# A change to a kernel

A Trainium2 kernel in raw Bass. Each change is traced through the code before it is run; then its result is given, and at the end why.

## The inputs

From the reference program:

~~~python
kernel_name = 'mk_macaron_d1_jaxref_r8_e97e4c'
~~~

The reference program's inputs, by name, type and shape:

~~~text
L0_attn_x: float32 [4, 256, 256]
L0_attn_Wq: float32 [256, 256]
L0_attn_Wk: float32 [256, 16]
L0_attn_Wv: float32 [256, 16]
L0_attn_Wo: float32 [256, 256]
L0_attn_bo: float32 [256]
L0_ffn_gate_weight: float32 [32, 256]
L0_ffn_gate_up_proj: float32 [32, 192, 256]
L0_ffn_down_proj: float32 [32, 256, 96]
L0_ffn_similarity: float32 [32, 32]
~~~

## The kernel

This version passes the check below. Parts that the changes do not touch are left out, as marked.

~~~python
import concourse.bass as bass
from concourse import mybir
from contextlib import ExitStack
P = 128
B, T, C = 4, 256, 256
NT = B * T // P
BT = T // P
KC = C // P
E, F = 32, 96
TOP, PRIM = 8, 4
SEC = TOP - PRIM
H, D = 16, 16
HB = P // D
EG = 4
G = E // EG
GC = EG * 2 * F
HC = GC // 2
FC = EG * F // P
RB = GC // P
STEPS = RB // 2 + FC
BIG = -1.0e30
EPS = 1e-5
HP = H // 2
HG = 4
VC = 3 * D + 1
SHIFT = 8.0
SMS = H // 4 + H // 2
MOVES = 3 * (H // HB)
PHASE = G * BT
ALL = 2 * B * PHASE
GU_BANKS = 3
JOBS_OF = {"GW": 1, "LNc": 1, "R1a": 1, "R1t": 1, "R2a": 1, "R2b0": 1, "R2b1": 1, "QK": 2, "SMT": 1,
           "OU1": 1, "OU2": 1, "PREP": 1} | {f"PS{w}": 2 for w in range(HP)} | {f"SM{m}": 1 for m in range(SMS)}
SPLIT = ("GW", "LNc", "QK", "PREP", "SMT")
PARTS = 4
LN = (("LNa", 0), ("LNb", 3), ("LNc", 6))
ROUTE = (("R1a", 9), ("R1t", 12), ("R1b", 15), ("R1c", 18), ("R2a", 21), ("R2b0", 24), ("R2b1", 25), ("R2c", 27), ("R2d", 30))
SM_AT, SM_EVERY, PS_AT = 22, 2, 57
ATTEND = ((("QK", 10),) + tuple((f"SM{m}", SM_AT + SM_EVERY * m) for m in range(SMS)) + (("SMT", SM_AT + SM_EVERY * SMS),)
          + tuple((f"PV{w}", PS_AT + PARTS * (w + 1)) for w in range(HP)) + tuple((f"PS{w}", PS_AT + PARTS * w) for w in range(HP))
          + tuple((f"OUn{i}", PS_AT + PARTS * 2 * (i + 1)) for i in range(H // HG))
          + (("OU1", PS_AT + PARTS * HP + 2), ("OU2", PS_AT + PARTS * HP + 5)))
AGAIN = PS_AT + PARTS * HP + 8
FIRST_ROUTER = {1: 4, 2: 36, 3: 92}
PREP_PARTS = (0, 1, 3)
def make_schedule():
    before = [("LNa", 0), ("GW", 0), ("LNb", 0), ("LNc", 0), ("R1a", 0), ("R1t", 0), ("R1b", 0), ("PREP", 0),
              ("R1c", 0), ("R2a", 0), ("R2b0", 0), ("R2b1", 0), ("PREP", 1), ("R2c", 0), ("PREP", 2), ("R2d", 0)]
    after = {0: [("PREP", 3), ("PREP", 4)], 1: [("PREP", 5)]}
    for b, start in FIRST_ROUTER.items():
        for name, off in LN + ROUTE:
            after.setdefault(start + off, []).append((name, b))
    for b in range(B):
        start = PARTS * (PHASE * (b + 1) + 2) - 1
        for name, off in LN:
            after.setdefault(start + off, []).append((name, B + b))
            after.setdefault(start + AGAIN + off, []).append((name, 2 * B + b))
        for name, off in ATTEND:
            after.setdefault(start + off, []).append((name, b))
        for name, off in ROUTE:
            after.setdefault(start + AGAIN + off, []).append((name, B + b))
    per_slot = len(PREP_PARTS)
    for m in range(STEPS * (G - 1)):
        after.setdefault(PARTS * (m // per_slot) + PREP_PARTS[m % per_slot], []).append(("PREP", STEPS + m))
    return before, after
BEFORE, AFTER = make_schedule()
TANH_SLOTS = {part // PARTS for part in AFTER for name, _ in AFTER[part] if name[0:2] == "PS"}
PLAIN = (max(AFTER) // PARTS // BT + 1) * BT
ORDER = BEFORE + [step for part in sorted(AFTER) for step in AFTER[part]]
def buffer_users(names):
    users = [step for step in ORDER if step[0] in names]
    return dict(zip(users[1:], users))
WORK_BEFORE = buffer_users(("LNb", "LNc", "QK", "R2b0", "R2b1", "R2d", "OU1", "OU2"))
for partner, name in (("LNb", "LNc"), ("OU1", "OU2")):
    assert all(before[0] == partner for step, before in WORK_BEFORE.items() if step[0] == name)
for chain in (("LNa", "LNb", "LNc"), ("R1a", "R1t", "R1b", "R1c", "R2a", "R2b0", "R2b1", "R2c", "R2d")):
    assert all(before[0] == chain[chain.index(step[0]) - 1] for step, before in buffer_users(chain).items())
def number_jobs():
    job, copy, seq, jobs, copies, seen = {}, {}, {}, 0, 0, {}
    for step in ORDER:
        for i in range(JOBS_OF.get(step[0], 0)):
            job[step, i] = jobs
            jobs += 1
        if step[0] in SPLIT:
            copy[step] = copies
            copies += 1
        seq[step] = seen.get(step[0], 0)
        seen[step[0]] = seq[step] + 1
    return job, copy, seq
JOB, COPY, SEQ = number_jobs()
def phase_of(u):
    return u // PHASE % B, u % PHASE // BT, u % BT
def macaron(nc, x_in, wq, wk, wv, wo, bo, gate_w, gate_up, down, sim, out):
    f32, f32r, u32 = mybir.dt.float32, mybir.dt.float32r, mybir.dt.uint32
    bf16, f16 = mybir.dt.bfloat16, mybir.dt.float16
    ALU, ACT, AX = mybir.AluOpType, mybir.ActivationFunctionType, mybir.AxisListType.X
# ... lines 97 to 100 left out
    q_dram = nc.dram_tensor("q_dram", (B, 2, P, H // HB, T), f32, kind="Internal").ap()
    with ExitStack() as ctx:
        def sb(name, shape, dt, stack=ctx):
            return stack.enter_context(nc.sbuf_tensor(name, shape, dt))
        def sem(name):
            return ctx.enter_context(nc.semaphore(name))
        x = sb("x", [P, NT, C], f32)
        xt_hi = sb("xt_hi", [P, KC, B * T], f32r)
        xt_lo = sb("xt_lo", [P, KC, B * T], f32r)
# ... lines 110 to 116 left out
        cw = sb("cw", [P, NT, E], f32)
        with ExitStack() as first_phase:
            raw_gu = sb("raw_gu", [P, RB, C], f32, first_phase)
            raw_d = sb("raw_d", [P, KC, EG, F], f32, first_phase)
        qs = sb("qs", [P, H, T], f32r)
        probs = sb("probs", [P, 3 * T], f32)
        p_hi, p_lo = sb("p_hi", [P, 3 * T], f16), sb("p_lo", [P, 3 * T], f16)
        work = sb("work", [P, 2, 2 * T], f32)
        xn = work[:, 0, :].rearrange("p (i c) -> p i c", i=BT)
        attn_t, prod = xn, work[:, 0, :]
        q_hi, q_lo = work[:, 0, :].bitcast(f32r), work[:, 1, :].bitcast(f32r)
        wq_hi, wq_lo = sb("wq_hi", [P, KC, C], f32r), sb("wq_lo", [P, KC, C], f32r)
        wk_hi, wk_lo = sb("wk_hi", [P, KC, 7 * D], f32r), sb("wk_lo", [P, KC, 7 * D], f32r)
        wv_hi, wv_lo = sb("wv_hi", [P, KC, D], f32r), sb("wv_lo", [P, KC, D], f32r)
        wo_sb = sb("wo_sb", [P, KC, C], f32)
        rows_ = sb("rows_", [33, C + P], f32)
        neg_hi = rows_[0:H, 0:T].bitcast(f32r)
        bo_row, ones_row = rows_[32:33, 0:C], rows_[32:33, C:C + P]
        ks = sb("ks", [P, T], f32r)
        v_raw = sb("v_raw", [P, BT, D], f32)
        v3 = sb("v3", [P, 2, BT, VC], bf16)
        neg_max = sb("neg_max", [P, BT, H], f32)
        attn = sb("attn", [P, BT, C], f32)
        neg_lo = attn[0:H, 0, 0:T].bitcast(f32r)
        rsum, summed = sb("rsum", [P, BT, HG], f32), sb("summed", [P, BT, HG, D], f32)
        ident = sb("ident", [P, P], f32)
        ident_b = sb("ident_b", [P, P], bf16)
        hide_q = sb("hide_q", [P, P], bf16)
        hide_k = sb("hide_k", [P, P], bf16)
        iota = sb("iota", [P, E], f32)
# ... lines 147 to 163 left out
        def bank(name):
            return ctx.enter_context(nc.psum_tensor(name, [P, 512], f32))
        gu_banks = [bank(f"gu{i}") for i in range(GU_BANKS)]
        tr_bank, dn_bank, pv_bank = bank("tr"), bank("dn"), bank("pv")
        job_banks = [bank("job0"), bank("job1")]
        gu_banks.append(job_banks[0])
        pv = pv_bank[:, 0:BT * HG * VC].rearrange("p (i h d) -> p i h d", i=BT, h=HG)
        x_loaded = [sem(f"x_loaded{b}") for b in range(B)]
        gate_loaded, sim_loaded = sem("gate_loaded"), sem("sim_loaded")
        raw_loaded, wo_loaded = sem("raw_loaded"), sem("wo_loaded")
        gu_loaded, d_loaded = sem("gu_loaded"), sem("d_loaded")
        q_out, q_moved, max_moved, out_stored = sem("q_out"), sem("q_moved"), sem("max_moved"), sem("out_stored")
        pool_chain, sim_cleared = sem("pool_chain"), sem("sim_cleared")
        ident_ready, consts_ready, attn_w_ready = sem("ident_ready"), sem("consts_ready"), sem("attn_w_ready")
        dve_chain = sem("dve_chain")
        job_filled = sem("job_filled")
        job_copied = sem("job_copied")
        job_drained = [sem("job_drained0"), sem("job_drained1")]
        var_ready, rstd_ready, xn_ready = sem("var_ready"), sem("rstd_ready"), sem("xn_ready")
        router_exp, onehot_ready, cw_ready = sem("router_exp"), sem("onehot_ready"), sem("cw_ready")
        p_hi_ready, p_ready, v_ready = sem("p_hi_ready"), sem("p_ready"), sem("v_ready")
        probs_used, pv_read = sem("probs_used"), sem("pv_read")
        gu_done, gate_done = sem("gu_done"), sem("gate_done")
        h_ready = sem("h_ready")
        tr_done, ht_hi_ready, ht_ready = sem("tr_done"), sem("ht_hi_ready"), sem("ht_ready")
        dn_done, x_added = sem("dn_done"), sem("x_added")
        block = ctx.enter_context(nc.Block())
        def base(b):
            return 64 * (b % 2)
        def filled(eng, step, i=0):
            eng.wait_ge(job_filled, JOB[step, i] + 1)
        def drained(eng, step, i=0):
            j = JOB[step, i]
            eng.wait_ge(job_drained[j % 2], j // 2 + 1)
        def job_bank(step, i=0):
            return job_banks[JOB[step, i] % 2][:, :]
        def drained_sem(step, i=0):
            return job_drained[JOB[step, i] % 2]
        def prep_parts(s, bank_):
            if s < RB // 2:
                return [(raw_gu[:, 2 * s + r, k * P:(k + 1) * P], bank_[:, (k * 2 + r) * P:(k * 2 + r + 1) * P])
                        for k in range(KC) for r in range(2)]
            j = s - RB // 2
            flat = raw_d[:, :, :, :].rearrange("p k e f -> p k (e f)")
            return [(flat[:, k, j * P:(j + 1) * P], bank_[:, k * P:(k + 1) * P]) for k in range(KC)]
        def prep_out(w_gu, w_d, s, bank_):
            g, s = s // STEPS, s % STEPS
            if s < RB // 2:
                return (w_gu[:, g, :, 2 * s * P:2 * (s + 1) * P],
                        bank_[:, 0:4 * P].rearrange("p (k n) -> p k n", k=KC))
            return w_d[:, g, s - RB // 2, :], bank_[:, 0:KC * P]
        def sm_chunk(m):
            return (0, 4 * m, 4, P) if m < H // 4 else (1, 2 * (m - H // 4), 2, T)
        def work_free(eng, me):
            prev = WORK_BEFORE.get(me)
            if prev is None:
                return
            name, n = prev
            if name in ("LNc", "OU2"):
                filled(eng, prev)
            elif name in ("R2b0", "R2b1"):
                drained(eng, prev)
            elif name == "R2d":
                eng.wait_ge(cw_ready, n + 1)
            elif name == "QK":
                eng.wait_ge(q_out, 32 * (n + 1))
        def walk(part, step, plain_group, last):
            def slot(u, loop):
                for q in range(PARTS):
                    part(q, u, *phase_of(u), loop)
                    for name, n in AFTER.get(PARTS * u + q, ()):
                        step(name, n)
# ... lines 236 to 250 left out
        def _(sp):
            for b in range(B):
                sp.dma_start(x[:, BT * b:BT * (b + 1), :], x_rows[:, BT * b:BT * (b + 1), :]).then_inc(x_loaded[b], 16)
                if b == 0:
                    sp.wait_ge(sim_cleared, 1)
                    for n in range(SEC):
                        sp.dma_start(sim_bd[n * E:(n + 1) * E, n * E:(n + 1) * E], sim).then_inc(sim_loaded, 16)
                    sp.dma_start(raw_gu[:], gate_up_rows[0]).then_inc(gu_loaded, 16)
                    for k in range(KC):
                        sp.dma_start(raw_d[:, k], down_rows[0, k]).then_inc(d_loaded, 16)
            sp.dma_start(bo_row, bo.rearrange("(a c) -> a c", a=1)).then_inc(wo_loaded, 16)
            sp.dma_start(wo_sb[:], wo.rearrange("(k p) n -> p k n", p=P)).then_inc(wo_loaded, 16)
            sp.dma_start(probs[:, 0:KC * C].rearrange("p (k n) -> p k n", k=KC),
                         wq.rearrange("(k p) n -> p k n", p=P)).then_inc(raw_loaded, 16)
            raw_kv = probs[:, KC * C:KC * (C + 2 * D)].rearrange("p (k n) -> p k n", k=KC)
            sp.dma_start(raw_kv[:, :, 0:D], wk.rearrange("(k p) n -> p k n", p=P)).then_inc(raw_loaded, 16)
            sp.dma_start(raw_kv[:, :, D:2 * D], wv.rearrange("(k p) n -> p k n", p=P)).then_inc(raw_loaded, 16)
            for g in range(1, G):
                filled(sp, ("PREP", (g - 1) * STEPS + RB // 2 - 1))
                sp.dma_start(raw_gu[:], gate_up_rows[g]).then_inc(gu_loaded, 16)
                filled(sp, ("PREP", g * STEPS - 1))
                for k in range(KC):
                    sp.dma_start(raw_d[:, k], down_rows[g, k]).then_inc(d_loaded, 16)
            for b in range(B):
                drained(sp, ("QK", b), 0)
                if b == 0:
                    filled(sp, ("PREP", G * STEPS - 1))
                if b >= 2:
                    sp.wait_ge(probs_used, HP * (b - 1))
                for m, part in enumerate((q_hi, q_lo)):
                    sp.dma_start(q_dram[b, m].rearrange("p a t -> p (a t)"), part.bitcast(f32)).then_inc(q_out, 16)
                sp.wait_ge(q_out, 32 * (b + 1))
                for row, m in ((0, 0), (D, 1), (2 * D, 0)):
                    for blk in range(H // HB):
                        sp.dma_start(qs[base(b) + row:base(b) + row + D, blk * HB:(blk + 1) * HB, :].bitcast(f32),
                                     q_dram[b, m, :, blk, :].rearrange("(h d) t -> d h t", d=D)).then_inc(q_moved, 16)
                drained(sp, ("SMT", b))
                for m, part in enumerate((neg_hi, neg_lo)):
                    row = base(b) + 3 * D + m
                    sp.dma_start(qs[row:row + 1, :, :].bitcast(f32), part.bitcast(f32)).then_inc(max_moved, 16)
            for t in range(NT):
                b, i = t // BT, t % BT
                sp.wait_ge(x_added, PHASE * (B + b + 1) - BT + i + 1)
                sp.dma_start(out_rows[:, t, :], x[:, t, :]).then_inc(out_stored, 16)
            sp.wait_ge(out_stored, 16 * NT)
        @block.gpsimd
        def _(pool):
            steps = [0]
            def link(ins):
                steps[0] += 1
                ins.then_inc(pool_chain, 1)
                pool.wait_ge(pool_chain, steps[0])
            def rsqrt(n):
                pool.wait_ge(var_ready, n + 1)
                nc.gpsimd.tensor_tensor(rstd[:], var_eps[:], minus_half[:], ALU.pow).then_inc(rstd_ready, 1)
            nc.gpsimd.memset(sim_bd[:], 0.0).then_inc(sim_cleared, 1)
            link(nc.gpsimd.memset(ident[:], 0.0))
            link(nc.gpsimd.memset(minus_half[:], -0.5))
            link(nc.gpsimd.affine_select(out=ident[:], in_=ident[:], compare_op=ALU.not_equal, fill=1.0,
                                         base=0, pattern=[[-1, P]], channel_multiplier=1))
            nc.gpsimd.tensor_copy(ident_b[:], ident[:]).then_inc(ident_ready, 1)
            link(nc.gpsimd.iota(iota[:], pattern=[[1, E]], base=0, channel_multiplier=0,
                                allow_small_or_imprecise_dtypes=True))
# ... lines 314 to 316 left out
            rsqrt(0)
            pool.wait_ge(sim_loaded, 16 * SEC)
            nc.gpsimd.affine_select(out=sim_bd[:], in_=sim_bd[:], compare_op=ALU.not_equal, fill=1.0,
                                    base=0, pattern=[[-1, P]], channel_multiplier=1).then_inc(consts_ready, 1)
            link(nc.gpsimd.memset(hide_q[:], 0.0))
            link(nc.gpsimd.affine_select(out=hide_q[:], in_=hide_q[:], compare_op=ALU.is_ge, fill=BIG,
                                         base=0, pattern=[[1, P]], channel_multiplier=-1))
            link(nc.gpsimd.memset(hide_k[:], 0.0))
            link(nc.gpsimd.affine_select(out=hide_k[:], in_=hide_k[:], compare_op=ALU.is_ge, fill=BIG,
                                         base=0, pattern=[[-1, P]], channel_multiplier=1))
            link(nc.gpsimd.memset(v3[:, :, :, 3 * D:VC], 1.0))
            link(nc.gpsimd.memset(ks[32:64, :].bitcast(f32), 1.0))
            link(nc.gpsimd.memset(ks[96:128, :].bitcast(f32), 1.0))
            pool.wait_ge(raw_loaded, 16 * 3)
            link(nc.gpsimd.memset(wk_hi[:].bitcast(f32), 0.0))
            link(nc.gpsimd.memset(wk_lo[:].bitcast(f32), 0.0))
            raw = probs[:, 0:KC * C].rearrange("p (k n) -> p k n", k=KC)
            raw_kv = probs[:, KC * C:KC * (C + 2 * D)].rearrange("p (k n) -> p k n", k=KC)
            link(nc.gpsimd.tensor_copy(wq_hi[:], raw))
            link(nc.gpsimd.tensor_tensor(wq_lo[:], raw, wq_hi[:].bitcast(f32), ALU.subtract))
            link(nc.gpsimd.tensor_copy(wv_hi[:], raw_kv[:, :, D:2 * D]))
            link(nc.gpsimd.tensor_tensor(wv_lo[:], raw_kv[:, :, D:2 * D], wv_hi[:].bitcast(f32), ALU.subtract))
            for n in (0, 1, 2, 4, 5, 6):
                cols = slice(n * D, (n + 1) * D)
                link(nc.gpsimd.tensor_copy(wk_hi[:, :, cols], raw_kv[:, :, 0:D]))
                last = nc.gpsimd.tensor_tensor(wk_lo[:, :, cols], raw_kv[:, :, 0:D],
                                               wk_hi[:, :, cols].bitcast(f32), ALU.subtract)
                if n == 6:
                    last.then_inc(attn_w_ready, 1)
                else:
                    link(last)
            def split_v(n):
                drained(pool, ("QK", n), 1)
                if n >= 2:
                    pool.wait_ge(probs_used, HP * (n - 1))
                a, b, c = (v3[:, n % 2, :, m * D:(m + 1) * D] for m in range(3))
                link(nc.gpsimd.tensor_copy(a, v_raw[:]))
                link(nc.gpsimd.tensor_tensor(v_raw[:], v_raw[:], a, ALU.subtract))
                link(nc.gpsimd.tensor_copy(b, v_raw[:]))
                nc.gpsimd.tensor_tensor(c, v_raw[:], b, ALU.subtract).then_inc(v_ready, 1)
            def rest_of_probs(m):
                pool.wait_ge(p_hi_ready, m + 1)
                if m >= 1:
                    pool.wait_ge(probs_used, m)
                nc.gpsimd.tensor_tensor(p_lo[:], probs[:], p_hi[:], ALU.subtract).then_inc(p_ready, 1)
            for name, n in ORDER[1:]:
                if name == "LNa":
                    rsqrt(SEQ[name, n])
                elif name[0:2] == "PS":
                    rest_of_probs(HP * n + int(name[2:]))
                elif name == "QK":
                    split_v(n)
        @block.scalar
        def _(act):
            def copy(out_, in_, scale=1.0):
                return nc.scalar.activation(out_, in_, ACT.Copy, scale=scale)
            act.dma_start(attn[0:E, 0, :], gate_w).then_inc(gate_loaded, 16)
            def step(name, n):
                me = (name, n)
                if name == "PREP":
                    filled(act, me)
                    o, i = prep_out(wgu_hi, wd_hi, n, job_bank(me))
                    copy(o, i).then_inc(job_copied, 1)
                elif name == "GW":
                    filled(act, me)
                    copy(gw_hi[:].rearrange("p k e -> p (k e)"), job_bank(me)[:, 0:KC * E]).then_inc(job_copied, 1)
                elif name == "LNc":
                    filled(act, me)
                    cols = slice(T * (n % B), T * (n % B + 1))
                    copy(xt_hi[:, :, cols], job_bank(me).rearrange("p (k n) -> p k n", k=KC)).then_inc(job_copied, 1)
                elif name == "R1a":
                    filled(act, me)
                    if n >= 1:
                        filled(act, ("R2b1", n - 1))
                    copy(logits_t, job_bank(me)[0:E, 0:T]).then_inc(drained_sem(me), 1)
                elif name == "R1t":
                    drained(act, me)
                    nc.scalar.activation(pr[:], pr[:], ACT.Exp).then_inc(router_exp, 1)
                elif name == "R2a":
                    filled(act, me)
                    copy(onehot_t[:], job_bank(me)[:, 0:P].bitcast(bf16).rearrange("p (i n) -> p i n", i=BT))\
                        .then_inc(drained_sem(me), 1)
                elif name == "QK":
                    filled(act, me, 0)
                    work_free(act, me)
                    copy(q_hi, job_bank(me, 0), scale=D ** -0.5).then_inc(job_copied, 1)
                elif name == "SMT":
                    filled(act, me)
                    if n >= 1:
                        act.wait_ge(max_moved, 32 * n)
                    nc.scalar.activation(neg_hi, job_bank(me)[0:H, 0:T], ACT.Copy, bias=SHIFT).then_inc(job_copied, 1)
                elif name[0:2] == "PS":
                    w = int(name[2:])
                    if n == 0 and w == 0:
                        act.wait_ge(attn_w_ready, 1)
                    for half, (lo, hi) in enumerate(((0, 2 * T), (2 * T, 3 * T))):
                        filled(act, me, half)
                        if half == 0 and HP * n + w >= 1:
                            act.wait_ge(p_ready, HP * n + w)
                        nc.scalar.activation(probs[:, lo:hi], job_bank(me, half)[:, 0:hi - lo], ACT.Exp)\
                            .then_inc(drained_sem(me, half), 1)
                    for half in range(2):
                        drained(act, me, half)
                    if HP * n + w >= 1:
                        act.wait_ge(probs_used, HP * n + w)
                    copy(p_hi[:], probs[:]).then_inc(p_hi_ready, 1)
                elif name == "OU1":
                    filled(act, me)
                    work_free(act, me)
                    copy(attn_t, job_bank(me).rearrange("p (i n) -> p i n", i=BT)).then_inc(drained_sem(me), 1)
            def gate(a, u, i, loop):
                act.wait_ge(gu_done, u * 2 + a + 1)
                if a == 0 and not (isinstance(u, int) and u < 2):
                    act.wait_ge(tr_done, u - 1)
                src = gu_banks[(2 * i + a) if loop else (2 * u + a) % GU_BANKS]
                gate_cols = src[:, 0:HC].rearrange("p (e n) -> p e n", e=2)[:, :, 0:F]
                if isinstance(u, int) and u in TANH_SLOTS:
                    nc.scalar.activation(h[:, i, 2 * a:2 * a + 2, :], gate_cols, ACT.Tanh, scale=0.5).then_inc(gate_done, 1)
                else:
                    nc.scalar.activation(h[:, i, 2 * a:2 * a + 2, :], gate_cols, ACT.Silu).then_inc(gate_done, 1)
            def keep_hi(u, i):
                act.wait_ge(tr_done, u + 1)
                if not (isinstance(u, int) and u < 2):
                    act.wait_ge(dn_done, u - 1)
                copy(ht_hi[:, i, :], tr_bank[:, 0:FC * P]).then_inc(ht_hi_ready, 1)
            def part(q, u, b, g, i, loop):
                if q < 2:
                    gate(q, u, i, loop)
                elif q == 2 and not (isinstance(u, int) and u < 1):
                    keep_hi(u - 1, 1 - i)
            def plain_group(u0, b, g0):
                with act.Fori(g0, G) as g:
                    for i in range(BT):
                        for q in range(PARTS):
                            part(q, g * BT + (u0 + i), b, g, i, True)
            walk(part, step, plain_group, lambda: keep_hi(ALL - 1, 1))
        @block.vector
        def _(dve):
            steps = [0]
            V = nc.vector
            def link(ins):
                steps[0] += 1
                ins.then_inc(dve_chain, 1)
                dve.wait_ge(dve_chain, steps[0])
            four = [P, BT, SEC, PRIM]
            def choose(n, b, oh, w8):
                link(V.tensor_reduce(best[:], cand[:], AX, ALU.max))
                link(V.tensor_tensor(pick[:], cand[:], best[:, :, :, None].to_broadcast(four), ALU.is_equal))
                link(V.tensor_tensor(pick[:], pick[:], rank[:, None, None, :].to_broadcast(four), ALU.mult))
                V.tensor_scalar(best[:], best[:], 0.5, None, ALU.is_ge)
                link(V.tensor_reduce(gain[:], pick[:], AX, ALU.max))
                V.tensor_tensor(moved[:], best[:], w8[:, :, PRIM:TOP], ALU.mult)
                link(V.tensor_tensor(pick[:], pick[:], gain[:, :, :, None].to_broadcast(four), ALU.is_equal))
                V.tensor_tensor(slot_w[:, :, PRIM:TOP], w8[:, :, PRIM:TOP], moved[:], ALU.subtract)
                link(V.tensor_tensor(pick[:], pick[:], moved[:, :, :, None].to_broadcast(four), ALU.mult))
                link(V.tensor_reduce(gain[:], pick[:].rearrange("p i j k -> p i k j"), AX, ALU.add))
                link(V.tensor_tensor(slot_w[:, :, 0:PRIM], w8[:, :, 0:PRIM], gain[:], ALU.add))
            def compare(me, i, oh):
                prod4 = prod.rearrange("p (j k e) -> p j k e", j=SEC, k=PRIM)
                rows = job_bank(me)[:, 0:P].rearrange("p (j e) -> p j e", j=SEC)
                V.tensor_tensor(prod4, rows[:, :, None, :].to_broadcast([P, SEC, PRIM, E]),
                                oh[:, i, None, 0:PRIM, :].to_broadcast([P, SEC, PRIM, E]), ALU.mult)\
                    .then_inc(drained_sem(me), 1)
                drained(dve, me)
                link(V.tensor_reduce(cand[:, i], prod4, AX, ALU.add))
            def step(name, n):
                me = (name, n)
                b, oh, w8 = n % B, onehot[:], top[:]
                if name == "PREP":
                    dve.wait_ge(job_copied, COPY[me] + 1)
                    o, i = prep_out(wgu_lo, wd_lo, n, job_bank(me))
                    o_hi, _ = prep_out(wgu_hi, wd_hi, n, job_bank(me))
                    V.tensor_tensor(o, i, o_hi.bitcast(f32), ALU.subtract).then_inc(drained_sem(me), 1)
                elif name == "GW":
                    dve.wait_ge(job_copied, COPY[me] + 1)
                    V.tensor_tensor(gw_lo[:].rearrange("p k e -> p (k e)"), job_bank(me)[:, 0:KC * E],
                                    gw_hi[:].rearrange("p k e -> p (k e)").bitcast(f32), ALU.subtract)\
                        .then_inc(drained_sem(me), 1)
                elif name == "LNa":
                    if n < B:
# ... lines 497 to 515 left out
                elif name == "LNc":
                    dve.wait_ge(job_copied, COPY[me] + 1)
                    cols = slice(T * b, T * (b + 1))
                    V.tensor_tensor(xt_lo[:, :, cols], job_bank(me).rearrange("p (k n) -> p k n", k=KC),
                                    xt_hi[:, :, cols].bitcast(f32), ALU.subtract).then_inc(drained_sem(me), 1)
                    drained(dve, me)
                elif name == "R1t":
# ... lines 523 to 525 left out
                    V.tensor_tensor(pr[:], logits, pmax[:, :, None].to_broadcast([P, BT, E]), ALU.subtract)\
                        .then_inc(drained_sem(me), 1)
                elif name == "R1b":
                    dve.wait_ge(router_exp, n + 1)
# ... lines 530 to 559 left out
                    prod8 = prod.rearrange("p (i k e) -> p i k e", i=BT, k=TOP)
                    link(V.tensor_tensor(prod8, oh, slot_w[:, :, :, None].to_broadcast([P, BT, TOP, E]), ALU.mult))
                    V.tensor_reduce(cw[:, BT * b:BT * (b + 1), :], prod8.rearrange("p i k e -> p i e k"), AX, ALU.add)\
                        .then_inc(cw_ready, 1)
                    dve.wait_ge(cw_ready, n + 1)
                elif name == "QK":
                    dve.wait_ge(job_copied, COPY[me] + 1)
                    V.scalar_tensor_tensor(q_lo, job_bank(me, 0), D ** -0.5, q_hi.bitcast(f32),
                                           ALU.mult, ALU.subtract).then_inc(drained_sem(me, 0), 1)
                    filled(dve, me, 1)
                    if n == 0:
                        dve.wait_ge(attn_w_ready, 1)
                    if n >= 1:
                        dve.wait_ge(v_ready, n)
                    if n >= 2:
                        dve.wait_ge(probs_used, HP * (n - 1))
                    kv = job_bank(me, 1)
                    o = base(n)
                    link(V.tensor_copy(ks[o:o + 3 * D, :], kv[o:o + 3 * D, 0:T]))
                    low = slice(o + 2 * D, o + 3 * D)
                    V.tensor_tensor(ks[low, :], kv[low, 0:T], ks[low, :].bitcast(f32), ALU.subtract)
                    V.tensor_copy(v_raw[:], kv[:, T:T + BT * D].rearrange("p (i d) -> p i d", i=BT))\
                        .then_inc(drained_sem(me, 1), 1)
                elif name == "SMT":
                    dve.wait_ge(job_copied, COPY[me] + 1)
                    if n >= 1:
                        filled(dve, ("OU1", n - 1))
                    V.scalar_tensor_tensor(neg_lo, job_bank(me)[0:H, 0:T], SHIFT, neg_hi.bitcast(f32),
                                           ALU.add, ALU.subtract).then_inc(drained_sem(me), 1)
                elif name[0:2] == "SM":
                    i, hh, heads, _ = sm_chunk(int(name[2:]))
                    filled(dve, me)
                    V.tensor_reduce(neg_max[:, i, hh:hh + heads], job_bank(me).rearrange("p (a n) -> p a n", a=heads),
                                    AX, ALU.max, negate=True).then_inc(drained_sem(me), 1)
                elif name[0:3] == "OUn":
                    g = int(name[3])
# ... lines 596 to 604 left out
                elif name == "OU2":
                    filled(dve, me)
                    tiles = slice(BT * n, BT * (n + 1))
                    V.tensor_tensor(x[:, tiles, :], job_bank(me).rearrange("p (i c) -> p i c", i=BT), x[:, tiles, :],
                                    ALU.add).then_inc(drained_sem(me), 1)
            def weigh(a, u, b, g, i, loop):
                if isinstance(u, int) and u % PHASE == 0 and a == 0:
# ... lines 612 to 623 left out
            def keep_lo(u, i):
                dve.wait_ge(ht_hi_ready, u + 1)
                if not (isinstance(u, int) and u < 2):
                    dve.wait_ge(dn_done, u - 1)
                V.tensor_tensor(ht_lo[:, i, :], tr_bank[:, 0:FC * P], ht_hi[:, i, :].bitcast(f32),
                                ALU.subtract).then_inc(ht_ready, 1)
            def add(u, t):
                half = 0.25 if isinstance(u, int) and u in TANH_SLOTS else 0.5
                dve.wait_ge(dn_done, u + 1)
                if not (isinstance(u, int) and u < 2):
                    dve.wait_ge(x_added, u - 1)
                V.scalar_tensor_tensor(x[:, t, :], dn_bank[:, 0:C], half, x[:, t, :], ALU.mult, ALU.add).then_inc(x_added, 1)
            def part(q, u, b, g, i, loop):
                if q < 2:
                    weigh(q, u, b, g, i, loop)
                elif q == 2 and not (isinstance(u, int) and u < 1):
                    keep_lo(u - 1, 1 - i)
                elif q == 3 and not (isinstance(u, int) and u < 2):
                    b2 = phase_of(u - 2)[0] if isinstance(u, int) else b
                    add(u - 2, BT * b2 + i)
            def plain_group(u0, b, g0):
                with dve.Fori(g0, G) as g:
                    for i in range(BT):
                        for q in range(PARTS):
                            part(q, g * BT + (u0 + i), b, g, i, True)
            def last():
                keep_lo(ALL - 1, 1)
                add(ALL - 2, NT - 2)
                add(ALL - 1, NT - 1)
            walk(part, step, plain_group, last)
        @block.tensor
        def _(pe):
            def mm(out_, lhs, rhs, start, stop, **kw):
                return nc.tensor.matmul(out_, lhs, rhs, start=start, stop=stop, **kw)
            def claim(step, i=0):
                j = JOB[step, i]
                if j >= 2:
                    pe.wait_ge(job_drained[j % 2], j // 2)
                return job_banks[j % 2][:, :]
            def split_product(out_, parts):
                for m, (lhs, rhs) in enumerate(parts):
                    ins = mm(out_, lhs, rhs, m == 0, m == len(parts) - 1)
                return ins
            def three(a_hi, a_lo, b_hi, b_lo):
                return [(a_lo, b_hi), (a_hi, b_lo), (a_hi, b_hi)]
            def step(name, n):
# ... lines 670 to 673 left out
                if name == "PREP":
                    if n % STEPS == 0:
                        pe.wait_ge(gu_loaded, 16 * (n // STEPS + 1))
                    if n % STEPS == RB // 2:
                        pe.wait_ge(d_loaded, 16 * KC * (n // STEPS + 1))
                    dst = claim(me)
                    for raw, place in prep_parts(n % STEPS, dst):
                        ins = nc.tensor.transpose(place, raw, ident[:])
                    ins.then_inc(job_filled, 1)
                elif name == "GW":
                    pe.wait_ge(ident_ready, 1)
                    pe.wait_ge(gate_loaded, 16)
                    dst = claim(me)
                    for k in range(KC):
                        ins = nc.tensor.transpose(dst[:, k * E:(k + 1) * E], attn[0:E, 0, k * P:(k + 1) * P], ident[0:E, 0:E])
                    ins.then_inc(job_filled, 1)
                elif name == "LNc":
                    dst = claim(me)
                    pe.wait_ge(xn_ready, SEQ[me] + 1)
                    for k in range(KC):
                        for i in range(BT):
                            ins = nc.tensor.transpose(dst[:, (k * BT + i) * P:(k * BT + i + 1) * P],
                                                      xn[:, i, k * P:(k + 1) * P], ident[:])
                    ins.then_inc(job_filled, 1)
                elif name == "R1a":
                    dst = claim(me)
# ... lines 700 to 703 left out
                    for m, (a, w) in enumerate(((xt_hi, gw_lo), (xt_hi, gw_hi), (xt_lo, gw_lo), (xt_lo, gw_hi))):
                        if m == 2:
                            drained(pe, ln)
                        for k in range(KC):
                            ins = mm(dst[0:E, 0:T], w[:, k, :], a[:, k, cols], m == k == 0, m == 3 and k == KC - 1)
                    ins.then_inc(job_filled, 1)
                elif name == "R1t":
                    dst = claim(me)
                    drained(pe, ("R1a", n))
                    for i in range(BT):
                        ins = nc.tensor.transpose(dst[:, i * E:(i + 1) * E], logits_t[:, i * P:(i + 1) * P], ident[0:E, 0:E])
                    ins.then_inc(job_filled, 1)
                elif name == "R2a":
                    flipped = claim(me)[:, 0:P].bitcast(bf16)
# ... lines 718 to 720 left out
                    for i in range(BT):
                        ins = nc.tensor.transpose(flipped[:, i * P:(i + 1) * P],
                                                  onehot[:, i, PRIM:TOP, :].rearrange("p k e -> p (k e)"), ident_b[:])
                    ins.then_inc(job_filled, 1)
                elif name[0:3] == "R2b":
                    dst = claim(me)
                    drained(pe, ("R2a", n))
                    mm(dst[:, 0:P], onehot_t[:, int(name[3]), :], sim_bd[:], True, True).then_inc(job_filled, 1)
                elif name == "QK":
                    dst = claim(me, 0)
                    drained(pe, ("LNc", B + n))
                    if n == 0:
                        pe.wait_ge(attn_w_ready, 1)
                    for blk in range(H // HB):
                        w = slice(blk * P, (blk + 1) * P)
                        ins = split_product(dst[:, blk * T:(blk + 1) * T],
                                            [p_ for k in range(KC) for p_ in
                                             three(wq_hi[:, k, w], wq_lo[:, k, w], xt_hi[:, k, cols], xt_lo[:, k, cols])])
                    ins.then_inc(job_filled, 1)
                    dst = claim(me, 1)
                    split_product(dst[0:7 * D, 0:T], [p_ for k in range(KC) for p_ in
                                                      three(wk_hi[:, k, :], wk_lo[:, k, :], xt_hi[:, k, cols], xt_lo[:, k, cols])])
                    for i in range(BT):
                        ins = split_product(dst[:, T + i * D:T + (i + 1) * D],
                                            [p_ for k in range(KC) for p_ in
                                             three(xt_hi[:, k, tok[i]], xt_lo[:, k, tok[i]], wv_hi[:, k, :], wv_lo[:, k, :])])
                    ins.then_inc(job_filled, 1)
                elif name == "SMT":
                    dst = claim(me)
                    for m in (SMS - 2, SMS - 1):
                        drained(pe, (f"SM{m}", n))
                    for i in range(BT):
                        ins = nc.tensor.transpose(dst[0:H, i * P:(i + 1) * P], neg_max[:, i, :], ident[:])
                    ins.then_inc(job_filled, 1)
                elif name[0:2] == "SM":
                    if name == "SM0":
                        pe.wait_ge(q_moved, 16 * MOVES * (n + 1))
                        drained(pe, ("QK", n), 1)
                    rows = slice(base(n), base(n) + 3 * D)
                    i, hh, heads, width = sm_chunk(int(name[2:]))
                    dst = claim(me)
                    mm(dst.rearrange("p (a n) -> p a n", a=heads)[:, :, width - P:width], hide_q[:],
                       ident_b[:, None, :].to_broadcast([P, heads, P]), True, False, skip_group_check=True)
                    for a in range(heads):
                        ins = mm(dst[:, a * width:(a + 1) * width], qs[rows, hh + a, i * P:(i + 1) * P],
                                 ks[rows, 0:width], False, a == heads - 1, skip_group_check=True)
                    ins.then_inc(job_filled, 1)
                elif name[0:2] == "PS":
                    scores(n, int(name[2:]))
                elif name[0:2] == "PV":
                    times_v(n, int(name[2:]))
                elif name == "OU1":
                    dst = claim(me)
                    pe.wait_ge(pv_read, H // HG * (n + 1))
                    for i in range(BT):
                        for k in range(KC):
                            ins = nc.tensor.transpose(dst[:, (i * KC + k) * P:(i * KC + k + 1) * P],
                                                      attn[:, i, k * P:(k + 1) * P], ident[:])
                    ins.then_inc(job_filled, 1)
                elif name == "OU2":
                    dst = claim(me)
# ... lines 782 to 784 left out
                    for i in range(BT):
                        cols = slice(i * C, (i + 1) * C)
                        mm(dst[:, cols], ones_row, bo_row, True, False)
                        for k in range(KC):
                            ins = mm(dst[:, cols], attn_t[:, i, k * P:(k + 1) * P], wo_sb[:, k, :], False, k == KC - 1)
                    ins.then_inc(job_filled, 1)
            def scores(n, w):
                me = (f"PS{w}", n)
# ... lines 793 to 798 left out
                mm(dst[:, :, 0:P], hide_k[:], diagonal, True, False, skip_group_check=True)
                mm(dst, ks[rows, 0:P], qs[rows, heads, :], False, True, skip_group_check=True).then_inc(job_filled, 1)
                dst = claim(me, 1)[:, 0:2 * P].rearrange("p (a n) -> p a n", a=2)
                mm(dst, hide_k[:], diagonal, True, False, skip_group_check=True)
                mm(dst, ks[rows, P:T], qs[rows, heads, P:T], False, True, skip_group_check=True).then_inc(job_filled, 1)
            def times_v(n, w):
                pe.wait_ge(p_ready, HP * n + w + 1)
                if w == 0:
                    pe.wait_ge(v_ready, n + 1)
                if 2 * w % HG == 0 and HP * n + w > 0:
                    pe.wait_ge(pv_read, (HP * n + w) * 2 // HG)
# ... lines 810 to 838 left out
            def transpose_h(u, i):
                pe.wait_ge(h_ready, u * 2 + 2)
                if not (isinstance(u, int) and u < 1):
                    pe.wait_ge(ht_ready, u)
                flat = h[:, i].rearrange("p e f -> p (e f)")
                for j in range(FC):
                    ins = nc.tensor.transpose(tr_bank[:, j * P:(j + 1) * P], flat[:, j * P:(j + 1) * P], ident[:])
                ins.then_inc(tr_done, 1)
            def down_products(u, g, i):
                if isinstance(u, int) and u < PHASE and i == 0:
                    for s in range(RB // 2, STEPS):
                        drained(pe, ("PREP", STEPS * g + s))
                pe.wait_ge(ht_ready, u + 1)
                if not (isinstance(u, int) and u < 1):
                    pe.wait_ge(x_added, u)
                ins = split_product(dn_bank[:, 0:C], [p_ for j in range(FC) for p_ in
                                                      three(ht_hi[:, i, j * P:(j + 1) * P], ht_lo[:, i, j * P:(j + 1) * P],
                                                            wd_hi[:, g, j, :], wd_lo[:, g, j, :])])
                ins.then_inc(dn_done, 1)
            def part(q, u, b, g, i, loop):
                if q < 2:
                    gate_up_products(q, u, b, g, i, loop)
                elif q == 2 and not (isinstance(u, int) and u < 1):
                    transpose_h(u - 1, 1 - i)
                elif q == 3 and not (isinstance(u, int) and u < 2):
                    down_products(u - 2, phase_of(u - 2)[1] if isinstance(u, int) else g - 1, i)
            def plain_group(u0, b, g0):
                if u0 + g0 * BT == PLAIN:
                    pe.wait_ge(h_ready, 2 * PLAIN)
                with pe.Fori(g0, G) as g:
                    for i in range(BT):
                        for q in range(PARTS):
                            part(q, g * BT + (u0 + i), b, g, i, True)
            def last():
                transpose_h(ALL - 1, 1)
                down_products(ALL - 2, G - 1, 0)
                down_products(ALL - 1, G - 1, 1)
            walk(part, step, plain_group, last)
_INS = ["L0_attn_x", "L0_attn_Wq", "L0_attn_Wk", "L0_attn_Wv", "L0_attn_Wo", "L0_attn_bo",
        "L0_ffn_gate_weight", "L0_ffn_gate_up_proj", "L0_ffn_down_proj", "L0_ffn_similarity"]
def kernel(**inputs):
# ... lines 880 to 885 left out
    for name in _INS:
        a = _np.ascontiguousarray(inputs[name])
        arrays[f"in_{name}"] = a
        args.append(nc.dram_tensor(f"in_{name}", a.shape, _mybir.dt.from_np(a.dtype), kind="ExternalInput").ap())
    args.append(nc.dram_tensor("out_x", (B, T, C), _mybir.dt.float32, kind="ExternalOutput").ap())
# ... lines 891 to 894 left out
~~~

## The check

Each version is built for the chip and then run in the instruction-level simulator with its race detector on. The run must end, and the outputs must be finite and agree with the reference within bounds. A version can fail by a data race, a semaphore race, a deadlock, NaN or inf, wrong values, a read of memory that it has not written, or a refusal by the build. The simulator fills memory that was never written with NaN and refuses most reads of bytes that still belong to an earlier tile.

## Change 1, to the kernel above

~~~diff
--- before.py
+++ after.py
@@ -29,24 +29,26 @@
 PHASE = G * BT
 ALL = 2 * B * PHASE
 GU_BANKS = 3
-JOBS_OF = {"GW": 1, "LNc": 1, "R1a": 1, "R1t": 1, "R2a": 1, "R2b0": 1, "R2b1": 1, "QK": 2, "SMT": 1,
+JOBS_OF = {"GW": 1, "LNc": 1, "R1a": 1, "R1t": 1, "R2a": 1, "R2b0": 1, "R2b1": 1, "QK": 2, "VT": 1, "SMT": 1,
            "OU1": 1, "OU2": 1, "PREP": 1} | {f"PS{w}": 2 for w in range(HP)} | {f"SM{m}": 1 for m in range(SMS)}
 SPLIT = ("GW", "LNc", "QK", "PREP", "SMT")
 PARTS = 4
 LN = (("LNa", 0), ("LNb", 3), ("LNc", 6))
 ROUTE = (("R1a", 9), ("R1t", 12), ("R1b", 15), ("R1c", 18), ("R2a", 21), ("R2b0", 24), ("R2b1", 25), ("R2c", 27), ("R2d", 30))
 SM_AT, SM_EVERY, PS_AT = 22, 2, 57
-ATTEND = ((("QK", 10),) + tuple((f"SM{m}", SM_AT + SM_EVERY * m) for m in range(SMS)) + (("SMT", SM_AT + SM_EVERY * SMS),)
+ATTEND = ((("QK", 10), ("VT", 10 + 2)) + tuple((f"SM{m}", SM_AT + SM_EVERY * m) for m in range(SMS)) + (("SMT", SM_AT + SM_EVERY * SMS),)
           + tuple((f"PV{w}", PS_AT + PARTS * (w + 1)) for w in range(HP)) + tuple((f"PS{w}", PS_AT + PARTS * w) for w in range(HP))
           + tuple((f"OUn{i}", PS_AT + PARTS * 2 * (i + 1)) for i in range(H // HG))
           + (("OU1", PS_AT + PARTS * HP + 2), ("OU2", PS_AT + PARTS * HP + 5)))
 AGAIN = PS_AT + PARTS * HP + 8
 FIRST_ROUTER = {1: 4, 2: 36, 3: 92}
+PREPS_BEFORE = 3
+FIRST_PREPS = (0, 0, 1, 2, 3, 4, 5, 6, 7)
 PREP_PARTS = (0, 1, 3)
 def make_schedule():
     before = [("LNa", 0), ("GW", 0), ("LNb", 0), ("LNc", 0), ("R1a", 0), ("R1t", 0), ("R1b", 0), ("PREP", 0),
               ("R1c", 0), ("R2a", 0), ("R2b0", 0), ("R2b1", 0), ("PREP", 1), ("R2c", 0), ("PREP", 2), ("R2d", 0)]
-    after = {0: [("PREP", 3), ("PREP", 4)], 1: [("PREP", 5)]}
+    after = {}
     for b, start in FIRST_ROUTER.items():
         for name, off in LN + ROUTE:
             after.setdefault(start + off, []).append((name, b))
@@ -59,8 +61,10 @@
             after.setdefault(start + off, []).append((name, b))
         for name, off in ROUTE:
             after.setdefault(start + AGAIN + off, []).append((name, B + b))
+    for s, part in zip(range(PREPS_BEFORE, 2 * STEPS), FIRST_PREPS):
+        after.setdefault(part, []).append(("PREP", s))
     per_slot = len(PREP_PARTS)
-    for m in range(STEPS * (G - 1)):
+    for m in range(STEPS, STEPS * (G - 1)):
         after.setdefault(PARTS * (m // per_slot) + PREP_PARTS[m % per_slot], []).append(("PREP", STEPS + m))
     return before, after
 BEFORE, AFTER = make_schedule()
@@ -126,11 +130,11 @@
         attn_t, prod = xn, work[:, 0, :]
         q_hi, q_lo = work[:, 0, :].bitcast(f32r), work[:, 1, :].bitcast(f32r)
         wq_hi, wq_lo = sb("wq_hi", [P, KC, C], f32r), sb("wq_lo", [P, KC, C], f32r)
-        wk_hi, wk_lo = sb("wk_hi", [P, KC, 7 * D], f32r), sb("wk_lo", [P, KC, 7 * D], f32r)
-        wv_hi, wv_lo = sb("wv_hi", [P, KC, D], f32r), sb("wv_lo", [P, KC, D], f32r)
+        wkv_hi, wkv_lo = sb("wkv_hi", [P, KC, P], f32r), sb("wkv_lo", [P, KC, P], f32r)
         wo_sb = sb("wo_sb", [P, KC, C], f32)
-        rows_ = sb("rows_", [33, C + P], f32)
+        rows_ = sb("rows_", [P, C + P], f32)
         neg_hi = rows_[0:H, 0:T].bitcast(f32r)
+        v_t = rows_[P - 2 * D:P, 0:T]
         bo_row, ones_row = rows_[32:33, 0:C], rows_[32:33, C:C + P]
         ks = sb("ks", [P, T], f32r)
         v_raw = sb("v_raw", [P, BT, D], f32)
@@ -181,7 +185,8 @@
         job_drained = [sem("job_drained0"), sem("job_drained1")]
         var_ready, rstd_ready, xn_ready = sem("var_ready"), sem("rstd_ready"), sem("xn_ready")
         router_exp, onehot_ready, cw_ready = sem("router_exp"), sem("onehot_ready"), sem("cw_ready")
-        p_hi_ready, p_ready, v_ready = sem("p_hi_ready"), sem("p_ready"), sem("v_ready")
+        p_hi_ready, p_ready = sem("p_hi_ready"), sem("p_ready")
+        v_t_ready, v_ready = sem("v_t_ready"), sem("v_ready")
         probs_used, pv_read = sem("probs_used"), sem("pv_read")
         gu_done, gate_done = sem("gu_done"), sem("gate_done")
         h_ready = sem("h_ready")
@@ -328,25 +333,23 @@
             link(nc.gpsimd.memset(ks[32:64, :].bitcast(f32), 1.0))
             link(nc.gpsimd.memset(ks[96:128, :].bitcast(f32), 1.0))
             pool.wait_ge(raw_loaded, 16 * 3)
-            link(nc.gpsimd.memset(wk_hi[:].bitcast(f32), 0.0))
-            link(nc.gpsimd.memset(wk_lo[:].bitcast(f32), 0.0))
+            link(nc.gpsimd.memset(wkv_hi[:].bitcast(f32), 0.0))
+            link(nc.gpsimd.memset(wkv_lo[:].bitcast(f32), 0.0))
             raw = probs[:, 0:KC * C].rearrange("p (k n) -> p k n", k=KC)
             raw_kv = probs[:, KC * C:KC * (C + 2 * D)].rearrange("p (k n) -> p k n", k=KC)
             link(nc.gpsimd.tensor_copy(wq_hi[:], raw))
             link(nc.gpsimd.tensor_tensor(wq_lo[:], raw, wq_hi[:].bitcast(f32), ALU.subtract))
-            link(nc.gpsimd.tensor_copy(wv_hi[:], raw_kv[:, :, D:2 * D]))
-            link(nc.gpsimd.tensor_tensor(wv_lo[:], raw_kv[:, :, D:2 * D], wv_hi[:].bitcast(f32), ALU.subtract))
-            for n in (0, 1, 2, 4, 5, 6):
+            for n in (0, 1, 2, 4, 5, 6, 7):
                 cols = slice(n * D, (n + 1) * D)
-                link(nc.gpsimd.tensor_copy(wk_hi[:, :, cols], raw_kv[:, :, 0:D]))
-                last = nc.gpsimd.tensor_tensor(wk_lo[:, :, cols], raw_kv[:, :, 0:D],
-                                               wk_hi[:, :, cols].bitcast(f32), ALU.subtract)
-                if n == 6:
+                raw = raw_kv[:, :, D:2 * D] if n == 7 else raw_kv[:, :, 0:D]
+                link(nc.gpsimd.tensor_copy(wkv_hi[:, :, cols], raw))
+                last = nc.gpsimd.tensor_tensor(wkv_lo[:, :, cols], raw, wkv_hi[:, :, cols].bitcast(f32), ALU.subtract)
+                if n == 7:
                     last.then_inc(attn_w_ready, 1)
                 else:
                     link(last)
             def split_v(n):
-                drained(pool, ("QK", n), 1)
+                drained(pool, ("VT", n))
                 if n >= 2:
                     pool.wait_ge(probs_used, HP * (n - 1))
                 a, b, c = (v3[:, n % 2, :, m * D:(m + 1) * D] for m in range(3))
@@ -364,7 +367,7 @@
                     rsqrt(SEQ[name, n])
                 elif name[0:2] == "PS":
                     rest_of_probs(HP * n + int(name[2:]))
-                elif name == "QK":
+                elif name == "VT":
                     split_v(n)
         @block.scalar
         def _(act):
@@ -400,6 +403,10 @@
                     filled(act, me, 0)
                     work_free(act, me)
                     copy(q_hi, job_bank(me, 0), scale=D ** -0.5).then_inc(job_copied, 1)
+                    filled(act, me, 1)
+                    if n >= 1:
+                        filled(act, ("VT", n - 1))
+                    copy(v_t, job_bank(me, 1)[P - 2 * D:P, 0:T]).then_inc(v_t_ready, 1)
                 elif name == "SMT":
                     filled(act, me)
                     if n >= 1:
@@ -569,17 +576,21 @@
                     filled(dve, me, 1)
                     if n == 0:
                         dve.wait_ge(attn_w_ready, 1)
-                    if n >= 1:
-                        dve.wait_ge(v_ready, n)
                     if n >= 2:
                         dve.wait_ge(probs_used, HP * (n - 1))
+                    dve.wait_ge(v_t_ready, n + 1)
                     kv = job_bank(me, 1)
                     o = base(n)
                     link(V.tensor_copy(ks[o:o + 3 * D, :], kv[o:o + 3 * D, 0:T]))
                     low = slice(o + 2 * D, o + 3 * D)
-                    V.tensor_tensor(ks[low, :], kv[low, 0:T], ks[low, :].bitcast(f32), ALU.subtract)
-                    V.tensor_copy(v_raw[:], kv[:, T:T + BT * D].rearrange("p (i d) -> p i d", i=BT))\
+                    V.tensor_tensor(ks[low, :], kv[low, 0:T], ks[low, :].bitcast(f32), ALU.subtract)\
                         .then_inc(drained_sem(me, 1), 1)
+                elif name == "VT":
+                    filled(dve, me)
+                    if n >= 1:
+                        dve.wait_ge(v_ready, n)
+                    V.tensor_copy(v_raw[:], job_bank(me)[:, 0:BT * 2 * D].rearrange("p (i d) -> p i d", i=BT)[:, :, D:2 * D])\
+                        .then_inc(drained_sem(me), 1)
                 elif name == "SMT":
                     dve.wait_ge(job_copied, COPY[me] + 1)
                     if n >= 1:
@@ -738,12 +749,15 @@
                                              three(wq_hi[:, k, w], wq_lo[:, k, w], xt_hi[:, k, cols], xt_lo[:, k, cols])])
                     ins.then_inc(job_filled, 1)
                     dst = claim(me, 1)
-                    split_product(dst[0:7 * D, 0:T], [p_ for k in range(KC) for p_ in
-                                                      three(wk_hi[:, k, :], wk_lo[:, k, :], xt_hi[:, k, cols], xt_lo[:, k, cols])])
-                    for i in range(BT):
-                        ins = split_product(dst[:, T + i * D:T + (i + 1) * D],
-                                            [p_ for k in range(KC) for p_ in
-                                             three(xt_hi[:, k, tok[i]], xt_lo[:, k, tok[i]], wv_hi[:, k, :], wv_lo[:, k, :])])
+                    ins = split_product(dst[:, 0:T], [p_ for k in range(KC) for p_ in
+                                                      three(wkv_hi[:, k, :], wkv_lo[:, k, :], xt_hi[:, k, cols], xt_lo[:, k, cols])])
+                    ins.then_inc(job_filled, 1)
+                elif name == "VT":
+                    dst = claim(me)
+                    pe.wait_ge(v_t_ready, n + 1)
+                    for i in range(BT):
+                        ins = nc.tensor.transpose(dst[:, i * 2 * D:(i + 1) * 2 * D], v_t[:, i * P:(i + 1) * P],
+                                                  ident[P - 2 * D:P, P - 2 * D:P])
                     ins.then_inc(job_filled, 1)
                 elif name == "SMT":
                     dst = claim(me)
~~~

### Trace

1. The hunks, in order.
   - Constants: `JOBS_OF` gains `"VT": 1`, and `ATTEND` gains `("VT", 10 + 2)`. `PREPS_BEFORE` and `FIRST_PREPS` are new, and `after` starts empty.
   - `make_schedule`: PREP 3..11 go to listed parts, and the regular loop starts at m = STEPS.
   - SBUF: `wkv_hi/lo` [P, KC, P] replace `wk_*` and `wv_*`. `rows_` goes from 33 to 128 partitions, with `v_t` at partitions 96-127, columns 0-255.
   - Semaphores: `v_t_ready` is new.
   - Pool: weight split into eight 16-column groups; `split_v` moves from QK to VT.
   - ACT: QK also copies bank partitions 96-127 into `v_t`.
   - DVE: QK loses the `v_raw` copy and the `v_ready` wait, and gains a `v_t_ready` wait. VT is new.
   - PE: QK job 1 becomes one product group into `dst[:, 0:T]`. VT does two transposes.

2. PREP counts. GC = 768, RB = 6, FC = 3, STEPS = 6, G = 8. `range(3, 12)` has nine items and `FIRST_PREPS` nine parts: PREP 3 and 4 at part 0, 5 at 1, 6 at 2, 7 at 3, 8 at 4, 9 at 5, 10 at 6, 11 at 7. The loop then runs m = 6..41, giving PREP 12..47, with m = 6 at part 8. Totals are 3 + 9 + 36 = 48 = STEPS * G, in rising order.

3. Can a PREP come after its user in PE's own stream? Group 1 gate-up products begin at u = 2, part 8; PREP 6, 7, 8 sit at parts 2, 3, 4. Group 0 down products run in slot 2 at q = 3, part 11; PREP 3-5 are at parts 0-1. Group 1 down products are in slot 4, with PREP 9-11 at parts 5-7. Group 2 starts at part 16, and PREP 12-14 are at parts 8, 9, 11. Waits inside `gate_up_products` are left out, but every PREP precedes its first possible use.

4. Does the raw reload still match? For g = 1, SP waits `filled(PREP 2)`, loads `raw_gu`, then waits `filled(PREP 5)` and loads `raw_d`. PE's PREP 6 waits `gu_loaded` 32 and PREP 9 waits `d_loaded` 64. PREP 5 is before PREP 9 on PE, so no cycle forms.

5. Job numbering. `number_jobs` walks ORDER, and all engines follow that order. VT adds one job for each of 4 batches, so the last job's parity is unchanged. `gu_banks[3]` is `job_banks[0]` in plain loops. VT claims bank j%2 after job j-2 drained, and DVE's VT copy increments `drained_sem(me)` once. `job_filled` is incremented once per QK job and once for VT, agreeing with JOB.

6. Weights. The memsets zero both wkv tensors. Groups 0, 1, 2, 4, 5, 6 take wk; group 7, columns 112-127, takes `raw_kv[:, :, D:2 * D]`. Group 3 stays zero. `raw` is rebound only after the wq split used it. `attn_w_ready` is on the n = 7 low subtract, preceded by linked instructions, and PE waits for it at QK 0. All 128 columns are written before that read.

7. KV product. `dst[:, 0:T]` is 128 partitions by 256 columns, inside one bank, with six matmuls and one start. K rows for base 0 are partitions 0-47, and for base 64 partitions 64-111. V lies on 112-127. These are the same hi/lo products with the operands exchanged for V, so the values stay finite and equally precise.

8. ACT and DVE on one bank: can they collide? The Trainium skill's PSUM page says two engines on one bank and quadrant at once raise a collision, reads included. ACT reads partitions 96-127, and DVE for base 64 reads 64-111. DVE has `dve.wait_ge(v_t_ready, n + 1)` before `ks` is copied, and ACT's copy carries that increment. DVE's earlier `q_lo` reads the other job bank. Since DVE's drain follows ACT's read, PE's next claim is ordered after both. No overlap remains.

9. `v_t` lifetime. ACT writes after `filled(act, me, 1)`, and for n >= 1 also after `filled(act, ("VT", n - 1))`, which is PE's completed transposes. PE reads after `v_t_ready` n + 1. For n = 0, 1, 3 the values are 1, 2, 4, incremented only by ACT in order. `neg_hi` uses partitions 0-15 and the bias row partition 32, so the other tenants of `rows_` are disjoint even while SP's DMA reads `neg_hi`.

10. Legality of the VT transposes. Input is [32, 128] at partition 96, the identity is `ident[96:128, 96:128]`, a true 32 by 32 identity block, and the output is [128, 32] at columns 0-31 and 32-63. The skill's TensorE page names 0/32/64/96 as start partitions for row tiles, and 32 rows from 96 end at 128. Both operands start at 96. Does another row tile write this bank at the same time? The claim wait leaves only these two, both of the same row tile. The ACT copy also starts at 96 with 32 partitions.

11. DVE VT reads columns 0-63 as two blocks of 32 and takes columns 16-31 of each, which came from partitions 112-127: V. Shapes are [128, 2, 16] on both sides. All bytes read were written by the transposes.

12. `v_raw` reuse. DVE VT n waits `v_ready` n, which Pool raises on the last subtract of `split_v(n - 1)`. Pool starts `split_v(n)` after VT drained. The dropped `v_ready` wait in QK protected only `v_raw`, now written in VT. `ks` keeps its own `probs_used` wait, and SM0 waits QK job 1 drained, now on the low-`ks` subtract, which follows the linked copy.

13. Deadlock around VT. Starts are 64 parts apart, so QK n+1 falls at offset 74 of batch n and VT at 76, between PS4 at 73 and PS5 at 77. PE's VT waits for ACT's QK step, which needs PE's QK fills, the older VT fill and `work_free` on an earlier LNc fill. Between QK and VT, PE runs a transpose at q = 2 and a down product at q = 3, which need earlier DVE parts. DVE's QK needs only ACT's copy. Pool's `split_v(n+1)` comes after PS4 and before PS5, and nothing issued earlier than VT waits on `rest_of_probs` for PS5. No cycle appears.

14. Space: 112 + 16 columns became 128, and `rows_` keeps its bytes per partition, since a short tile reserves them on every partition.

15. Weighing: no fault follows from the printed lines. The riskiest new access is ACT's read of bank partitions 96-127 beside DVE's `ks` reads, closed by `dve.wait_ge(v_t_ready, n + 1)`. A residual doubt is the builder's treatment of operands at partition 96, which the skill supports. The forecast is a pass.

Verdict before the run: it passes the check (chance of passing: 82 in 100).

### Result

The version passed the check.

## Why change 1 passed

A near version failed with a data race:

~~~text
PsumBankConflict: PSUM bank conflict (core 0): Activation READ(job0) and the earlier DVE READ(job0) both use PSUM bank 6, partitions 96-127, and nothing orders them: the earlier instruction is DVE instruction #481 and engine Activation is only synchronized with DVE instructions through #468.
Prior Instruction I-2754 : DVE TensorCopy wait:S[job_filled]>=103 out=[dt.float32r@ks_set+16384:[[256, 48], [1, 256]]] in=[dt.float32@job0_set+32768:[[512, 48], [1, 256]]]  update:S[dve_chain]++1
[cut]
~~~

From that version to this one:

~~~diff
--- before.py
+++ after.py
@@ -579,9 +579,9 @@
                     if n >= 2:
                         dve.wait_ge(probs_used, HP * (n - 1))
+                    dve.wait_ge(v_t_ready, n + 1)
                     kv = job_bank(me, 1)
                     o = base(n)
                     link(V.tensor_copy(ks[o:o + 3 * D, :], kv[o:o + 3 * D, 0:T]))
                     low = slice(o + 2 * D, o + 3 * D)
-                    dve.wait_ge(v_t_ready, n + 1)
                     V.tensor_tensor(ks[low, :], kv[low, 0:T], ks[low, :].bitcast(f32), ALU.subtract)\
                         .then_inc(drained_sem(me, 1), 1)
~~~

The place most easily broken is the bank of QK's second job. The change makes a second engine read it: ACT's `copy(v_t, job_bank(me, 1)[P - 2 * D:P, 0:T])` covers partitions 96-127, while DVE's `ks` copy reads `kv[o:o + 3 * D, 0:T]`. With `base(n)` = 64, for odd n, that is partitions 64-111, so both touch quadrant 96-127. The deciding rule is the Trainium skill's PSUM page: two engines in one bank and quadrant at once collide, two reads included. The simulator's message applies the same bank and quadrant rule, to two accesses that nothing orders.

`dve.wait_ge(v_t_ready, n + 1)` stands before both DVE reads, and ACT's copy carries the increment, so ACT has finished first.

In the near version that wait stood after the `ks` copy and guarded only the subtract. The message names exactly that copy: a DVE TensorCopy into `ks_set` at element 16384 = 64 * 256, reading `job0_set` at 32768 = 64 * 512, 48 partitions, after `job_filled` >= 103. That is job 102, even, hence `job0`. It conflicts with Activation's read of bank 6, partitions 96-127. For even n DVE reads partitions 0-47, and no quadrant is shared.

On a chip. No chip run of this version is shown, and a pass in the simulator leaves that open.

The trace in hindsight. The forecast was right, and step 8 decided it: it asked whether ACT and DVE share a bank and closed it with the line that the near version has too late.

One count in step 1 is false: "weight split into eight 16-column groups". The loop `(0, 1, 2, 4, 5, 6, 7)` fills seven; group 3 is only zeroed, as step 6 says.

Step 13 is also false where it says that DVE's QK needs only ACT's copy. That step also waits for PE's fill with `filled(dve, me, 1)`, for `attn_w_ready` when n is 0, and for `probs_used` when n is at least 2. The change did not add these waits, and the run ended without a deadlock.

The other recounts hold: 3 + 9 + 36 = 48 PREP steps, starts 64 parts apart, QK at 74 and VT at 76 between PS4 at 73 and PS5 at 77.

The pass settles, for the build and simulator, step 15's doubt about operands at partition 96. Step 3 leaves the waits inside `gate_up_products`, which are not printed.

To carry over. When a change gives a second engine a read of a PSUM bank that another engine already reads, compare the partition ranges by 32-partition quadrant for every base offset, and check that the ordering wait precedes the first overlapping read, not just a later one.
